# A change to a kernel

A Trainium2 kernel in raw Bass. Each change is traced through the code before it is run; then its result is given, and at the end why.

## The inputs

From the reference program:

~~~python
kernel_name = 'mk_metaformer_d1_conv_nhwc256_r2_303303'
~~~

The reference program's inputs, by name, type and shape:

~~~text
x: float32 [1, 64, 128, 128]
L0_conv_ln_w: float32 [64, 128, 128]
L0_conv_ln_b: float32 [64, 128, 128]
L0_conv_wq: float32 [128, 64]
L0_conv_wk: float32 [128, 64]
L0_conv_wv: float32 [128, 64]
L0_conv_wb: float32 [4, 64]
L0_conv_wg_w: float32 [128, 64]
L0_conv_wg_b: float32 [128]
L0_conv_wrep_w: float32 [64, 128]
L0_conv_wrep_b: float32 [64]
L0_ffn_Wg: float32 [128, 8]
L0_ffn_bg: float32 [8]
L0_ffn_W1: float32 [8, 128, 512]
L0_ffn_b1: float32 [8, 512]
L0_ffn_W2: float32 [8, 512, 128]
L0_ffn_b2: float32 [8, 128]
~~~

## The kernel

This version passes the check below. Parts that the changes do not touch are left out, as marked.

~~~python
from contextlib import ExitStack
import concourse.bass as bass
from concourse import mybir
P = 128
F32 = mybir.dt.float32
F32R = mybir.dt.float32r
F16 = mybir.dt.float16
I32 = mybir.dt.int32
ALU = mybir.AluOpType
ACT = mybir.ActivationFunctionType
AX_X = mybir.AxisListType.X
RSQRT_SEED = float(0x5F3759DF)
BIG = 3.0e38
class Chain:
    def __init__(self, engine, sem):
        self.engine, self.sem, self.count = engine, sem, 0
# ... lines 17 to 20 left out
def wait(engine, sem, value):
    if isinstance(value, int) and value <= 0:
        return
    engine.wait_ge(sem, value)
def rsqrt(nc, chain, y, v, a, b):
    seed_bits = a.bitcast(I32)
    chain.link(nc.vector.tensor_scalar(seed_bits, v.bitcast(I32), 1, None, ALU.arith_shift_right))
    chain.link(nc.vector.tensor_scalar(y.bitcast(I32), seed_bits, -1.0, RSQRT_SEED, ALU.mult, ALU.add))
    for _ in range(3):
# ... lines 30 to 32 left out
def build(nc, x, ln_w, ln_b, wq, wk, wv, wb, wg_w, wg_b, wrep_w, wrep_b, Wg, bg, W1, b1, W2, b2, out):
    _, C, H, W = x.shape
# ... lines 35 to 37 left out
    HALF = H // 2
    R = 4
    UNITS = H // R
    NQ = R * W
    ROWSTATS = 6
    CH = 4
    CR = HALF // CH
    E, _, HID = W1.shape
    HB = HID // P
    TOKENS = C * H
    TILE = 256
# ... lines 49 to 55 stand in the diff
        def sb(name, shape, dt=F32):
            return ctx.enter_context(nc.sbuf_tensor(name, shape, dt))
        def psum(name, shape=(P, 512), dt=F32):
            return ctx.enter_context(nc.psum_tensor(name, list(shape), dt))
        def sem(name):
            return ctx.enter_context(nc.semaphore(name))
        xt = sb("xt", [P, HALF, W])
        shared = sb("shared", [P, HALF, W])
        lnw_sb, lnb_sb = (shared[:, n * 2 * CR:(n + 1) * 2 * CR, :].rearrange("p (a r) w -> p a r w", a=2) for n in range(2))
        lnb_at = [lnb_sb[:, 0], lnb_sb[:, 1], lnw_sb[:, 0], lnw_sb[:, 1]]
        identity = sb("identity", [P, P])
# ... lines 67 to 76 left out
        xsq = sb("xsq", [P, 2 * CH])
# ... lines 78 to 81 left out
        ebits = sb("ebits", [P, 4], I32)
        ebits2 = sb("ebits2", [P, 4], I32)
# ... lines 84 to 93 left out
        wg_sb = sb("wg_sb", [P, E])
# ... lines 95 to 100 left out
        before = sb("before", [P, P])
        counts = sb("counts", [P, 2 * E])
        tiles_i = sb("tiles_i", [P, E], I32)
        tiles_f = [sb(f"tiles_f{k}", [P, E]) for k in range(3)]
        token_id = sb("token_id", [P, HALF])
        tile_no = sb("tile_no", [1, SLOT_TILES])
        tile_expert = sb("tile_expert", [1, SLOT_TILES])
        tile_cmp = sb("tile_cmp", [1, SLOT_TILES])
# ... lines 109 to 114 stand in the diff
        bgate_all = sb("bgate_all", [P, E])
        tiles_j = sb("tiles_j", [P, E], I32)
        first_row = sb("first_row", [P, E])
# ... lines 118 to 121 left out
        x1 = sba("x1", [P, HALF, W])
        wraw = sba("wraw", [P, 4, 2, C])
        w4h = sba("w4h", [P, 4, P], F32R)
        w4l = sba("w4l", [P, 2, 4, P], F32R)
        wrep_raw = sba("wrep_raw", [C, HC])
        wrep_ordered = sba("wrep_ordered", [C, HC])
# ... lines 128 to 133 left out
        bias_rows = sba("bias_rows", [2 * NH, HALF * W])
# ... lines 135 to 138 left out
        L = [sba(f"L{p}", [P, NH, R, P]) for p in range(2)]
        dve_square_junk = L[1][:].rearrange("p h i k -> p (h i k)")[:, 0:CR * W // 2]
        square_junk = L[0][:].rearrange("p h i k -> p (h i k)")[:, 0:CR * W // 2]
        lmin = [sba(f"lmin{p}", [P, NH * R]) for p in range(2)]
        ph = [sba(f"ph{p}", [P, NH * P], F16) for p in range(2)]
        pl = [sba(f"pl{p}", [P, NH * P], F16) for p in range(2)]
        vh = [sba(f"vh{p}", [P, R, NH, D + 1], F16) for p in range(2)]
        vl = [sba(f"vl{p}", [P, R, NH, D + 1], F16) for p in range(2)]
        gt = [sba(f"gt{p}", [P, R, HC]) for p in range(2)]
        turn = [sba(f"turn{k}", [P, 1]) for k in range(2)]
        rden = [sba(f"rden{k}", [P, 2, NH]) for k in range(2)]
        on = [sba(f"on{k}", [P, 2, HC]) for k in range(2)]
        og = [sba(f"og{p}", [P, R, HC]) for p in range(2)]
# ... lines 152 to 155 left out
        def sbm(name, shape, dt=F32):
            return ctx.enter_context(nc.sbuf_tensor(name, shape, dt))
        pay = sbm("pay", [P, HALF, ROW])
        w_h = [sbm(f"w{n}_h", [P, E, HB, P], F16) for n in (1, 2)]
# ... lines 160 to 167 stand in the diff
        r_a = sbm("r_a", [P, HALF, E])
        r_b = sbm("r_b", [P, HALF, E])
        oh = [sbm(f"oh{k}", [P, HALF, E]) for k in range(2)]
        picked = sbm("picked", [P, HALF, E])
        top = [sbm(f"top{k}", [P, HALF]) for k in range(2)]
        key = sbm("key", [P, HALF])
        gate_e = sbm("gate_e", [P, HALF])
# ... lines 175 to 190 stand in the diff
        B = psum("B")
        AB = [A, B]
        x_in = [sem(f"x_in{c}") for c in range(CH)]
# ... lines 194 to 196 left out
        const_ready = sem("const_ready")
# ... lines 198 to 251 left out
        blanked = sem("blanked")
        xn_ready = sem("xn_ready")
        staged = sem("staged")
        stage_T = sem("stage_T")
        xnT_ready = sem("xnT_ready")
        lg_full = sem("lg_full")
# ... lines 258 to 260 left out
        gate_exp = sem("gate_exp")
        totals_ready = sem("totals_ready")
        totals_summed = sem("totals_summed")
# ... lines 264 to 282 stand in the diff
        y_added = sem("y_added")
        stored = sem("stored")
        xv = x[0].rearrange("c (f i) j -> f c i j", f=2)
# ... lines 286 to 289 left out
        def chunk(c):
            return slice(c * CR, (c + 1) * CR)
# ... lines 292 to 294 left out
        def attention_steps(step, engine):
            for s in range(FIRST):
                step(s, s % 2)
            with engine.Fori(FIRST // 2, UNITS // 2) as g:
                step(2 * g, 0)
                step(2 * g + 1, 1)
            for s in range(UNITS, LAST):
                step(s, s % 2)
        def unit(s, p, delay, operation, *args):
            u = s - delay
            if not isinstance(u, int) or 0 <= u < UNITS:
                operation(u, (p + delay) % 2, *args)
        def rows(u, p):
            if isinstance(u, int):
                return slice((u // 2) * R, (u // 2) * R + R)
            g0 = (u - p) * (R // 2)
            return bass.ds(g0, R)
        BODY = 8
        LOOPS = (5, 45, 77)
        def tile_steps(engine, step, extra=None):
# ... lines 315 to 337 stand in the diff
        def group_steps(engine, step):
            for s in range(4):
                step(s, s % 2)
            with engine.Fori(2, GROUPS // 2) as g:
                step(2 * g, 0)
                step(2 * g + 1, 1)
            for s in range(GROUPS, GROUPS + 2):
                step(s, s % 2)
        def group(s, p, delay, operation):
            g = s - delay
            if not isinstance(g, int) or 0 <= g < GROUPS:
                operation(g, (p + delay) % 2)
        def row_statistics(first, stop):
            for i in range(first, stop):
                last = nc.vector.bn_stats(rowstat[:, i, :], xt[:, i, :])
            return last
        def row_scales(chain, k, eps):
# ... lines 355 to 361 left out
            chain.link(nc.vector.scalar_tensor_tensor(var[:, k], tmp_b[:, k], 1.0 / W, tmp_a[:, k], ALU.mult, ALU.add))
            chain.link(nc.vector.tensor_scalar(rstd2[:, k], var[:, k], eps, None, ALU.add))
            rsqrt(nc, chain, rstd[:, k], rstd2[:, k], tmp_a[:, k], tmp_b[:, k])
        def power_of_two(chain, scale, square, bits, bits2):
            chain.link(nc.vector.tensor_scalar(bits, square.bitcast(I32), 23, None, ALU.arith_shift_right))
# ... lines 367 to 369 left out
            chain.link(nc.vector.tensor_scalar(scale.bitcast(I32), bits2, 23, None, ALU.arith_shift_left))
        @block.sync
        def _(sp):
            for c in range(CH):
                for f in range(2):
                    sp.dma_start(xt[f * C:(f + 1) * C, chunk(c), :], xv[f, :, chunk(c), :]).then_inc(x_in[c], 16)
                if c == 0:
                    for n, w in enumerate((wq, wk, wv, wg_w)):
                        for f in range(2):
                            sp.dma_start(wraw[:, n, f, :], w).then_inc(w_in, 16)
            for f in range(2):
                sp.dma_start(brep[f * C:(f + 1) * C, :], wrep_b.rearrange("(c o) -> c o", o=1)).then_inc(w_in, 16)
            sp.dma_start(wrep_raw[:], wrep_w).then_inc(w_in, 16)
            sp.dma_start(bgrow[:], wg_b.rearrange("(o c) -> o c", o=1)).then_inc(w_in, 16)
            for n in range(2):
                sp.wait_ge(bias_copied, (n + 1) * HALF // R // 2)
                some = slice(n * HALF // 2, (n + 1) * HALF // 2)
                for f in range(2):
                    for h in range(NH):
                        sp.dma_start(biasN[f * C + some.start:f * C + some.stop, h, :],
                                     bias_rows[f * NH + h:f * NH + h + 1, :].rearrange(
                                         "o (i k) -> o i k", i=HALF)[:, some, :]).then_inc(bias_in, 16)
            sp.wait_ge(x1_ready, CH)
            sp.dma_start(w_raw[0][:].rearrange("p a r w -> p (a r w)").rearrange("p (e h) -> p e h", e=E),
                         W1.rearrange("e d h -> d e h")).then_inc(ffn_in, 16)
            sp.dma_start(w_raw[1][:].rearrange("p a r w -> p (a r w)").rearrange("p (e b d) -> p e b d", e=E, b=HB),
                         W2.rearrange("e (b p) d -> p e b d", p=P)).then_inc(ffn_in, 16)
            for e in range(E):
                sp.dma_start(b1_sb[:, e, :], b1[e].rearrange("(b p) -> p b", p=P),
                             allow_slow_non_contiguous=True).then_inc(small_in, 16)
            sp.dma_start(b2_row[:], b2.rearrange("(o e) d -> o (e d)", o=1)).then_inc(small_in, 16)
            sp.dma_start(wg_sb[:], Wg).then_inc(small_in, 16)
# ... lines 402 to 437 stand in the diff
                    sp.dma_start(shared[f * C:(f + 1) * C, chunk(c), :], outputs_v[1][f, :, chunk(c), :]).then_inc(y_in[c], 16)
            for c in range(CH):
                sp.wait_ge(y_added, c + 1)
                for f in range(2):
                    sp.dma_start(outv[f, :, chunk(c), :], xt[f * C:(f + 1) * C, chunk(c), :]).then_inc(stored, 16)
            sp.wait_ge(stored, 32 * CH)
        @block.gpsimd
        def _(pool):
            chain = Chain(pool, pool_step)
            chain.link(nc.gpsimd.memset(identity[:], 0.0))
            chain.link(nc.gpsimd.affine_select(out=identity[:], in_=identity[:], compare_op=ALU.not_equal, fill=1.0,
                                               base=0, pattern=[[-1, P]], channel_multiplier=1))
            chain.link(nc.gpsimd.memset(wb_sb[:], 0.0))
            for f in range(2):
                pool.dma_start(wb_sb[f * C:(f + 1) * C, f * NH:(f + 1) * NH], wb.rearrange("h c -> c h"),
                               allow_slow_non_contiguous=True).then_inc(wb_in, 16)
# ... lines 454 to 459 left out
            for e in range(E):
                chain.link(nc.gpsimd.memset(order8[:, e:e + 1], float(E - e)))
            chain.link(nc.gpsimd.memset(before[:], 1.0))
            chain.link(nc.gpsimd.affine_select(out=before[:], in_=before[:], compare_op=ALU.is_gt, fill=0.0, base=0,
                                               pattern=[[1, P]], channel_multiplier=-1))
            for f in range(2):
                chain.link(nc.gpsimd.iota(token_id[f * C:(f + 1) * C, :], [[1, HALF]], base=f * HALF,
                                          channel_multiplier=H, allow_small_or_imprecise_dtypes=True))
# ... lines 468 to 474 stand in the diff
                    nc.gpsimd.tensor_copy(xf[:].rearrange("p (r w) -> p r w", w=W), x1[:, rows(u, 0), :]).then_inc(xf_ready, 1)
            def low_x(u, p):
                hi = slice(p * C, (p + 1) * C)
                lo = slice((1 - p) * C, (2 - p) * C)
                pool.wait_ge(xs_high, u + 1)
                wait(pool, og_ready, 2 * (u - 2))
                nc.gpsimd.tensor_tensor(xs[p][lo], xf[hi], xs[p][hi], ALU.subtract).then_inc(xs_ready, 1)
            def gate(u, p, half):
                pool.wait_ge(norm_done, 2 * u + half + 1)
                if half == 0:
                    wait(pool, ogt_full, u - 1)
                    pool.wait_ge(xs_ready, min(u + 3, UNITS) if isinstance(u, int) else u + 3)
# ... lines 487 to 490 left out
            def step(s, p):
                unit(s, p, 0, copy_x1)
                unit(s, p, 3, gate, 0)
                unit(s, p, 3, gate, 1)
# ... lines 495 to 512 stand in the diff
            pool.wait_ge(meta_ready, 2)
            due = [LEAD + (HALF - LEAD) * t // (SLOT_TILES - 8) for t in range(SLOT_TILES)]
# ... lines 515 to 525 stand in the diff
                if c >= 2:
                    act.wait_ge(lnw_used, c - 1)
                for f in range(2):
                    act.dma_start(lnw_sb[f * C:(f + 1) * C, c % 2], lwv[f, :, chunk(c), :]).then_inc(lnw_in[c % 2], 16)
                if c < 2:
                    for f in range(2):
                        act.dma_start(lnb_sb[f * C:(f + 1) * C, c % 2], lbv[f, :, chunk(c), :]).then_inc(lnb_in[c % 2], 16)
            chain = Chain(act, act_step)
            act.wait_ge(w_in, 12 * 16)
            nc.scalar.activation(wrep_ordered[:].rearrange("o (h c) -> o h c", h=NH),
                                 wrep_raw[:].rearrange("o (c h) -> o h c", h=NH), ACT.Copy).then_inc(wrep_reordered, 1)
            for n in range(3):
                chain.link(nc.scalar.activation(square_junk[:, 0:C], wraw[:, n, 0, :], ACT.Square,
                                                accum_out=sums[:, n:n + 1]))
            for c in range(2, CH):
                act.wait_ge(lnw_used, c + 1)
                for f in range(2):
                    act.dma_start(lnb_at[c][f * C:(f + 1) * C], lbv[f, :, chunk(c), :]).then_inc(lnb_in[c % 2], 16)
            for c in range(CH):
                act.wait_ge(x1_ready, c + 1)
                for k in range(2 if c < CH // 2 else 0):
                    last = nc.scalar.activation(square_junk.rearrange("p (r w) -> p r w", w=W),
                                                x1[:, c * CR + k * CR // 2:c * CR + (k + 1) * CR // 2, :],
                                                ACT.Square, accum_out=xsq[:, 2 * c + k:2 * c + k + 1])
                    if c == CH // 2 - 1 and k == 1:
# ... lines 551 to 553 left out
                for n in range(c * (CR // R), (c + 1) * (CR // R)):
                    act.wait_ge(bias_done, n + 1)
                    nc.scalar.activation(bias_rows[:, n * NQ:(n + 1) * NQ], S[n % 4][0:2 * NH, :], ACT.Copy).then_inc(bias_copied, 1)
            def high_x(u, p):
                act.wait_ge(xf_ready, (u - p) // 2 + 1)
                wait(act, vg_full, 2 * (u - 1))
                hi = slice(p * C, (p + 1) * C)
                nc.scalar.activation(xs[p][hi], xf[hi], ACT.Copy).then_inc(xs_high, 1)
            def high_qk(u, p, n):
                act.wait_ge(qk_full, 2 * u + n + 1)
                if n == 0:
                    wait(act, s_full, 2 * (u - 1))
                nc.scalar.activation(qk[n][0][p][:], A[:], ACT.Copy).then_inc(qk_high, 1)
            def gate_and_high_v(u, p, half):
                act.wait_ge(vg_full, 2 * u + half + 1)
                wait(act, og_ready, 2 * (u - 2) + half + 1)
                av = A[:].rearrange("p (r s c) -> p r s c", r=2, s=2)
                nc.scalar.activation(gt[p][:, 2 * half:2 * half + 2, :], av[:, :, 1, :], ACT.Tanh, scale=0.5)
                nc.scalar.activation(vh[p][:, 2 * half:2 * half + 2, :, 0:D],
                                     av[:, :, 0, :].rearrange("p r (h d) -> p r h d", d=D), ACT.Copy).then_inc(vg_high, 1)
            def high_p(u, p, i):
                act.wait_ge(pt_full, 4 * u + i + 1)
                wait(act, pv_done, 4 * u + i - 1)
                nc.scalar.activation(ph[i % 2][:], PT[i % 2][:], ACT.Copy).then_inc(ph_ready, 1)
            def exponentials(u, p, h):
                act.wait_ge(logits_ready, 4 * u + h + 1)
                for i in range(R):
                    last = nc.scalar.activation(L[p][:, h, i, :], L[p][:, h, i, :], ACT.Exp, scale=-1.0,
                                                bias=lmin[p][:, h * R + i:h * R + i + 1])
                last.then_inc(exp_done, 1)
            def high_og(u, p):
                act.wait_ge(ogt_full, u + 1)
                wait(act, oproj_done, u)
                nc.scalar.activation(ogT_h[:], B[:], ACT.Copy).then_inc(ogt_high, 1)
            def step(s, p):
                unit(s, p, 2, exponentials, 3)
                unit(s, p, 1, gate_and_high_v, 0)
                unit(s, p, 2, high_p, 0)
                unit(s, p, 0, high_x)
                unit(s, p, 2, high_p, 1)
                unit(s, p, 1, gate_and_high_v, 1)
                unit(s, p, 3, high_og)
                unit(s, p, 1, exponentials, 0)
                unit(s, p, 0, high_qk, 0)
                unit(s, p, 1, exponentials, 1)
                unit(s, p, 0, high_qk, 1)
                unit(s, p, 2, high_p, 2)
                unit(s, p, 2, high_p, 3)
                unit(s, p, 1, exponentials, 2)
            attention_steps(step, act)
# ... lines 604 to 614 stand in the diff
                nc.scalar.activation(lgT[p], S[p][0:E, :], ACT.Copy).then_inc(lgT_ready, 1)
            def step(s, p):
                group(s, p, 0, stage_rows)
                group(s, p, 1, copy_transposed)
                group(s, p, 2, copy_logits)
            group_steps(act, step)
# ... lines 621 to 630 left out
                else:
                    last.then_inc(wsq_ready, 1)
            act.wait_ge(hscale_ready, 1)
# ... lines 634 to 641 stand in the diff
                    nc.scalar.activation(fx_h[p][:], AB[p][:, 0:TILE], ACT.Copy).then_inc(fx_high, 1)
                if first:
                    t, p = s, q
                    e = expert_of(act, b1_at, s, HB)
                    for pair in range(2):
                        act.wait_ge(h_full, 2 * t + pair + 1)
                        for k in range(2):
                            b = 2 * pair + k
                            last = nc.scalar.activation(hf[p][:, b, :], S[2 * p + pair][:, k * TILE:(k + 1) * TILE], ACT.Gelu,
# ... lines 651 to 662 stand in the diff
            tile_steps(act, tile_step)
        @block.vector
        def _(dve):
            chain = Chain(dve, dve_step)
            for c in range(CH):
                loaded = range(c, c + 1) if c < CH - 2 else range(c, CH) if c == CH - 2 else range(0)
# ... lines 669 to 674 left out
                k = chunk(c)
# ... lines 676 to 684 left out
            dve.wait_ge(const_ready, 1)
# ... lines 686 to 693 left out
            dve.wait_ge(lnw_used, CH)
            for c in range(CH):
                k = chunk(c)
# ... lines 697 to 699 left out
            dve.wait_ge(x1_ready, CH)
            for k in range(CH, 2 * CH):
                half = x1[:, k * CR // 2:(k + 1) * CR // 2, :].rearrange("p r w -> p (r w)")
                chain.link(nc.vector.tensor_tensor_reduce(
                    dve_square_junk, half, half, scale=1.0, scalar=0.0, op0=ALU.mult, op1=ALU.add,
# ... lines 705 to 712 left out
            chain.link(nc.vector.tensor_scalar(bias_scale[:], scales[:, 0:1], scales[:, 1:2], float(D) ** 0.5, ALU.mult, ALU.mult))
# ... lines 714 to 742 left out
            def low_p(u, p, i):
                dve.wait_ge(ph_ready, 4 * u + i + 1)
                nc.vector.tensor_tensor(pl[i % 2][:], PT[i % 2][:], ph[i % 2][:], ALU.subtract).then_inc(pl_ready, 1)
            def logits(u, p, h):
                if h % 2 == 0:
                    dve.wait_ge(s_full, 2 * u + h // 2 + 1)
                    if h == 0:
                        wait(dve, pt_full, 4 * (u - 1))
                    nc.vector.memset(turn[h // 2][:], 0.0)
                for i in range(R):
                    last = nc.vector.tensor_tensor_reduce(
                        out=L[p][:, h, i, :], in0=S[h][:, i * P:(i + 1) * P], in1=biasN[:, h, :],
                        scale=logit_scale[:, 0:1], scalar=BIG, op0=ALU.add, op1=ALU.min,
                        accum_out=lmin[p][:, h * R + i:h * R + i + 1])
                last.then_inc(logits_ready, 1)
            def normalise(u, p, half):
                dve.wait_ge(pv_done, 4 * u + 2 * half + 2)
                ov = B[:, 0:2 * NH * (D + 1)].rearrange("p (r h d) -> p r h d", r=2, h=NH)
                wait(dve, og_ready, 2 * u + half - 1)
                nc.vector.reciprocal(rden[half][:], ov[:, :, :, D]).then_inc(rden_ready, 1)
                dve.wait_ge(rden_ready, 2 * u + half + 1)
                nc.vector.tensor_tensor(on[half][:].rearrange("p r (h d) -> p r h d", d=D), ov[:, :, :, 0:D],
                                        rden[half][:].unsqueeze(3).broadcast_to([P, 2, NH, D]), ALU.mult).then_inc(norm_done, 1)
# ... lines 766 to 773 left out
            def step(s, p):
                unit(s, p, 1, logits, 1)
                unit(s, p, 2, low_p, 0)
                unit(s, p, 2, low_p, 1)
                unit(s, p, 1, low_v, 1)
                unit(s, p, 3, low_og)
                unit(s, p, 1, logits, 2)
                unit(s, p, 0, low_qk, 0)
                unit(s, p, 3, residual)
                unit(s, p, 1, logits, 3)
                unit(s, p, 0, low_qk, 1)
                unit(s, p, 2, normalise, 0)
                unit(s, p, 2, low_p, 2)
                unit(s, p, 2, low_p, 3)
                unit(s, p, 0, logits, 0)
                unit(s, p, 2, normalise, 1)
                unit(s, p, 0, low_v, 0)
# ... lines 791 to 812 left out
            dve.wait_ge(const_ready, 1)
# ... lines 814 to 817 left out
            for k in range(2):
                chain.link(nc.vector.tensor_reduce(top[k][:], lg[:], AX_X, ALU.max))
                chain.link(nc.vector.tensor_tensor(r_a[:], lg[:], spread(top[k][:]), ALU.is_equal))
                chain.link(nc.vector.tensor_tensor(r_b[:], r_a[:], order8[:].unsqueeze(1).broadcast_to(rows_e), ALU.mult))
# ... lines 822 to 826 left out
            def route(k):
# ... lines 828 to 834 left out
                assert src is picked
# ... lines 836 to 840 left out
                chain.link(nc.vector.tensor_scalar(tiles_i[:], counts[:, E:2 * E], float(TILE - 1), None, ALU.add))
                chain.link(nc.vector.tensor_scalar(tiles_j[:], tiles_i[:], TILE.bit_length() - 1, None, ALU.arith_shift_right))
# ... lines 843 to 850 left out
                chain.link(nc.vector.scalar_tensor_tensor(first_row2[:], first_row[:], float(TILE), counts[:, 0:E], ALU.mult, ALU.add))
                chain.link(nc.vector.tensor_tensor(r_b[:], r_b[:], first_row2[:].unsqueeze(1).broadcast_to(rows_e), ALU.add))
# ... lines 853 to 856 left out
            def expert_table(k, inclusive):
# ... lines 858 to 861 left out
                mine = slice(k * SLOT_TILES, (k + 1) * SLOT_TILES)
                chain.link(nc.vector.tensor_scalar(w_at[:, mine], tile_expert[:], float(HID), None, ALU.mult))
                nc.vector.tensor_scalar(b1_at[:, mine], tile_expert[:], float(HB), None, ALU.mult).then_inc(table_ready, 1)
                dve.wait_ge(table_ready, k + 1)
            inclusive = route(0)
            dve.wait_ge(gate_exp, 1)
            chain.link(nc.vector.tensor_scalar(key[:], gate_e[:], 1.0, None, ALU.add))
# ... lines 869 to 875 stand in the diff
            chain.link(nc.vector.tensor_copy(gstat[:, 0:2], A[:, 0:2]))
            chain.link(nc.vector.tensor_scalar(gstat[:, 3:4], gstat[:, 0:1], float(4 * W), 1e-12, ALU.mult, ALU.add))
            chain.link(nc.vector.tensor_scalar(gstat[:, 4:6], gstat[:, 0:2], 1e-12, None, ALU.max))
# ... lines 879 to 892 left out
            for n in range(2):
                dve.wait_ge(w_high, n + 1)
                nc.vector.scalar_tensor_tensor(w_l[n][:].rearrange("p e b d -> p (e b d)"),
                                               w_raw[n][:].rearrange("p a r w -> p (a r w)"), hscale[:, n:n + 1],
# ... lines 897 to 914 stand in the diff
                        b = slice(2 * pair, 2 * pair + 2)
                        dve.wait_ge(gelu_done, 2 * t + pair + 1)
                        nc.vector.tensor_scalar(hh[p][:, b, :], hf[p][:, b, :], hscale[:, 2:3], None, ALU.mult).then_inc(hh_ready, 1)
                        dve.wait_ge(hh_ready, 2 * t + pair + 1)
                        nc.vector.scalar_tensor_tensor(hl[p][:, b, :], hf[p][:, b, :], hscale[:, 2:3], hh[p][:, b, :],
                                                       ALU.mult, ALU.subtract).then_inc(hl_ready, 1)
            dve.wait_ge(table_ready, 2)
            def add_first(g, j):
                if j == 0:
                    dve.wait_ge(y0_in, 32 * g + 32)
                k = bass.ds(g * CR + j * R, R)
                nc.vector.scalar_tensor_tensor(xt[:, k, :], shared[:, k, :], y_scale[:, 0:1], xt[:, k, :],
                                               ALU.mult, ALU.add).then_inc(y0_added, 1)
            tile_steps(dve, tile_step, add_first)
            dve.wait_ge(y0_added, HALF // R)
            for c in range(CH):
                dve.wait_ge(y_in[c], 32)
                nc.vector.scalar_tensor_tensor(xt[:, chunk(c), :], shared[:, chunk(c), :], y_scale[:, 0:1], xt[:, chunk(c), :],
                                               ALU.mult, ALU.add).then_inc(y_added, 1)
        @block.tensor
        def _(pe):
            pe.wait_ge(const_ready, 1)
            pe.wait_ge(w_in, 12 * 16)
            for n in range(4):
                last = nc.tensor.transpose(PT[0][:, n * P:(n + 1) * P], wraw[:, n].rearrange("o f c -> o (f c)"), identity[:])
            last.then_inc(w_transposed, 1)
            pe.wait_ge(wrep_reordered, 1)
            nc.tensor.transpose(PT[1][:, 0:C], wrep_ordered[:], identity[0:C, 0:C]).then_inc(wrep_transposed, 1)
# ... lines 943 to 945 left out
            for n in range(HALF // R):
                if n % (CR // R) == 0:
                    pe.wait_ge(x1_ready, n // (CR // R) + 1)
                if n == HALF // R - 3:
                    pe.wait_ge(sums_ready, 1)
                    nc.tensor.matmul(B[:, 0:4], ones[:], sums[:, 0:4], start=True, stop=True).then_inc(squares_summed, 1)
                wait(pe, bias_copied, n - 3)
                nc.tensor.matmul(S[n % 4][0:2 * NH, :], wb_sb[:], x1[:, n * R:(n + 1) * R, :].rearrange("p r w -> p (r w)"),
                                 start=True, stop=True).then_inc(bias_done, 1)
            pe.wait_ge(weights_ready, 1)
            def project_qk(u, p, n):
                if n == 0:
                    wait(pe, vg_low, 2 * u)
# ... lines 959 to 979 left out
            def scores(u, p, pair):
                if pair == 0:
                    pe.wait_ge(qk_low, 2 * u + 2)
                wait(pe, logits_ready, 4 * (u - 1) + 2 * pair + 2)
# ... lines 984 to 991 left out
            def transpose_p(u, p, i):
                if i == 0:
                    pe.wait_ge(exp_done, 4 * u + 4)
                wait(pe, pl_ready, 4 * u + i - 1)
# ... lines 996 to 998 left out
            def values(u, p, i):
# ... lines 1000 to 1002 left out
                if i == 0:
                    wait(pe, res_done, u)
# ... lines 1005 to 1014 left out
            def transpose_og(u, p):
                pe.wait_ge(og_ready, 2 * u + 2)
                for i in range(R):
                    last = nc.tensor.transpose(B[:, i * P:(i + 1) * P], og[p][:, i, :], identity[:])
# ... lines 1019 to 1024 left out
            def step(s, p):
                unit(s, p, 0, project_qk, 0)
                unit(s, p, 2, transpose_p, 2)
                unit(s, p, 3, project_out)
                unit(s, p, 0, project_qk, 1)
                unit(s, p, 2, values, 0)
                unit(s, p, 2, transpose_p, 3)
                unit(s, p, 2, values, 1)
                unit(s, p, 0, scores, 0)
                unit(s, p, 2, values, 2)
                unit(s, p, 0, project_vg, 0)
                unit(s, p, 2, values, 3)
                unit(s, p, 1, transpose_p, 0)
                unit(s, p, 1, transpose_p, 1)
                unit(s, p, 0, project_vg, 1)
                unit(s, p, 2, transpose_og)
                unit(s, p, 0, scores, 1)
            attention_steps(step, pe)
# ... lines 1043 to 1045 left out
            def transpose_rows(g, p):
                pe.wait_ge(staged, g + 1)
                wait(pe, xnT_ready, g - 1)
                for i in range(R):
                    last = nc.tensor.transpose(PT[p][:, i * P:(i + 1) * P], stage[p][:, i, :], identity[:])
                last.then_inc(stage_T, 1)
# ... lines 1052 to 1058 stand in the diff
                    last = nc.tensor.matmul(S[2][:, bass.ds(g * (R * E) + i * E, E)], lgT[p][:, i * P:(i + 1) * P],
                                            identity[0:E, 0:E], start=True, stop=True)
                last.then_inc(lg_T, 1)
            def step(s, p):
                group(s, p, 0, transpose_rows)
                group(s, p, 1, gate_logits)
                group(s, p, 2, transpose_logits)
            group_steps(pe, step)
# ... lines 1067 to 1069 left out
                nc.tensor.matmul(B[:, E:2 * E], ones[:], picked[:, HALF - 1, :], start=True, stop=True).then_inc(totals_summed, 1)
            pe.wait_ge(wsq_ready, 1)
            nc.tensor.matmul(A[:, 0:2], ones[:], wsq[:], start=True, stop=True).then_inc(wsq_summed, 1)
            pe.wait_ge(b1_summing, 1)
# ... lines 1074 to 1087 stand in the diff
                    e_first = expert_of(pe, w_at, s, HID)
                    pe.wait_ge(fx_ready, t + 1)
                    for pair in range(2):
                        for k in range(2):
                            dst = S[2 * p + pair][:, k * TILE:(k + 1) * TILE]
                            block_at = bass.ds(e_first + (2 * pair + k) * P, P)
                            nc.tensor.matmul(dst, w1_h[:, block_at], fx_h[p][:], start=True, stop=False)
                            nc.tensor.matmul(dst, w1_h[:, block_at], fx_l[p][:], start=False, stop=False)
                            last = nc.tensor.matmul(dst, w1_l[:, block_at], fx_h[p][:], start=False, stop=True)
                        last.then_inc(h_full, 1)
                if second:
                    t, p = s - 1, 1 - q
                    if e_second is None:
                        e_second = expert_of(pe, w_at, s - 1, HID)
                    wait(pe, y_ready, t - 1)
                    for k in range(2):
                        nc.tensor.matmul(PT[p][:, 0:2 * P].rearrange("p (k d) -> p k d", k=2), ones_x[:],
                                         b2_flat[0:1, bass.ds(e_second + k * P, P)].unsqueeze(1).broadcast_to([1, 2, P]),
                                         start=k == 0, stop=False, skip_group_check=True)
                    pe.wait_ge(hl_ready, 2 * t + 2)
                    for b in range(HB):
                        block_at = bass.ds(e_second + b * P, P)
                        for h_part, w_part in ((hh, w2_h), (hl, w2_h), (hh, w2_l)):
                            for k in range(2):
                                last = nc.tensor.matmul(PT[p][:, k * P:(k + 1) * P], h_part[p][:, b, k * P:(k + 1) * P],
                                                        w_part[:, block_at], start=False,
                                                        stop=b == HB - 1 and w_part is w2_l, skip_group_check=True)
                    last.then_inc(y_full, 1)
                return e_first
            pe.wait_ge(table_ready, 2)
            pe.wait_ge(w_split, 2)
            tile_steps(pe, tile_step)
# ... lines 1120 to 1122 left out
def kernel(**inputs):
# ... lines 1124 to 1128 left out
    for name in INPUTS:
        a = np.ascontiguousarray(inputs[name])
        arrays[f"in_{name}"] = a
        args.append(nc.dram_tensor(f"in_{name}", a.shape, mybir.dt.from_np(a.dtype), kind="ExternalInput").ap())
    out = nc.dram_tensor("out", list(inputs["x"].shape), F32, kind="ExternalOutput").ap()
# ... lines 1134 to 1136 left out
~~~

## The check

Each version is built for the chip and then run in the instruction-level simulator with its race detector on. The run must end, and the outputs must be finite and agree with the reference within bounds. A version can fail by a data race, a semaphore race, a deadlock, NaN or inf, wrong values, a read of memory that it has not written, or a refusal by the build. The simulator fills memory that was never written with NaN and refuses most reads of bytes that still belong to an earlier tile.

## Change 1, to the kernel above

~~~diff
--- before.py
+++ after.py
@@ -49,7 +49,8 @@
     SLOT_TILES = TOKENS // TILE + E - 1
     TILES = 2 * SLOT_TILES
     ROW = W + 4
-    NOWHERE = 1 << 20
+    IN_BUFS = 8
+    YO_BUFS = 4
     WPIECE = E * HID // UNITS
     assert W == P and H == P and 2 * C == P and HC == P and UNITS % 2 == 0
     with ExitStack() as ctx:
@@ -109,6 +110,7 @@
         w_at = sb("w_at", [1, TILES], I32)
         b1_at = sb("b1_at", [1, TILES], I32)
         blank = sb("blank", [P, ROW])
+        dump_place = sb("dump_place", [P, SLOT_TILES * TILE // P], I32)
         b1_flat = b1_sb[:].rearrange("p e b -> p (e b)")
         b1_sq = sb("b1_sq", [P, E * HB])
         b1_sum = sb("b1_sum", [P, 1])
@@ -160,8 +162,11 @@
         w_l = [sbm(f"w{n}_l", [P, E, HB, P], F16) for n in (1, 2)]
         b2_parts = sbm("b2_parts", [1, E, HB, P], F32R)
         ones_x = sbm("ones_x", [1, P], F32R)
-        stage = [sbm(f"stage{p}", [P, R, P]) for p in range(2)]
-        xnT = [sbm(f"xnT{p}", [P, R * P]) for p in range(2)]
+        rows_all = sbm("rows_all", [P, IN_BUFS, 2, ROW])
+        rows_in = [rows_all[:, b] for b in range(IN_BUFS)]
+        rows_flat = rows_all[:].rearrange("p b k w -> p (b k w)")
+        stage = [rows_flat[:, p * R * P:(p + 1) * R * P].rearrange("p (r w) -> p r w", r=R) for p in range(2)]
+        xnT = [rows_flat[:, (2 + p) * R * P:(3 + p) * R * P] for p in range(2)]
         hf = [sbm(f"hf{p}", [P, HB, TILE]) for p in range(2)]
         lgT = [hf[p][0:E].rearrange("p b t -> p (b t)")[:, 0:R * P] for p in range(2)]
         lg = sbm("lg", [P, HALF, E])
@@ -175,16 +180,15 @@
         weight = [sbm(f"weight{k}", [P, HALF]) for k in range(2)]
         posf = sbm("posf", [P, HALF])
         pos = [sbm(f"pos{k}", [P, HALF], I32) for k in range(2)]
-        rows_in = [sbm(f"rows_in{p}", [P, 2, ROW]) for p in range(2)]
         fx_h = [sbm(f"fx_h{p}", [P, TILE], F16) for p in range(2)]
         fx_l = [sbm(f"fx_l{p}", [P, TILE], F16) for p in range(2)]
         hh = [sbm(f"hh{p}", [P, HB, TILE], F16) for p in range(2)]
         hl = [sbm(f"hl{p}", [P, HB, TILE], F16) for p in range(2)]
-        meta = sbm("meta", [P, TILES, 2, 2])
-        yidx = [sbm(f"yidx{p}", [P, 2], I32) for p in range(2)]
-        yo = [sbm(f"yo{p}", [P, 2, P]) for p in range(2)]
+        yo = [sbm(f"yo{b}", [P, 2, P]) for b in range(YO_BUFS)]
+        pay_place = pay[:].bitcast(I32)[:, :, W + 1]
+        row_place = [r.bitcast(I32) for r in rows_in]
         routed = [nc.dram_tensor(f"routed{k}", [SLOT_TILES * TILE, ROW], F32, kind="Internal").ap() for k in range(2)]
-        expert_out = [nc.dram_tensor(f"expert_out{k}", [TOKENS + TILES, W], F32, kind="Internal").ap() for k in range(2)]
+        expert_out = [nc.dram_tensor(f"expert_out{k}", [TOKENS + SLOT_TILES * TILE, W], F32, kind="Internal").ap() for k in range(2)]
         S = [psum(f"S{h}") for h in range(NH)]
         PT = [psum(f"PT{i}") for i in range(2)]
         A = psum("A")
@@ -264,19 +268,17 @@
         meta_ready = sem("meta_ready")
         scattered = [sem(f"scattered{k}") for k in range(2)]
         table_ready = sem("table_ready")
-        rows_loaded = [sem(f"rows_loaded{p}") for p in range(2)]
+        rows_loaded = [sem(f"rows_loaded{b}") for b in range(IN_BUFS)]
         fxT_full = sem("fxT_full")
         fx_high = sem("fx_high")
         fx_ready = sem("fx_ready")
         h_full = sem("h_full")
         gelu_done = sem("gelu_done")
-        meta_kept = sem("meta_kept")
         hh_ready = sem("hh_ready")
         hl_ready = sem("hl_ready")
         y_full = sem("y_full")
         y_ready = sem("y_ready")
-        yidx_ready = sem("yidx_ready")
-        y_sent = [sem(f"y_sent{p}") for p in range(2)]
+        y_sent = [sem(f"y_sent{b}") for b in range(YO_BUFS)]
         y0_in = sem("y0_in")
         y0_added = sem("y0_added")
         y_in = [sem(f"y_in{c}") for c in range(CH)]
@@ -315,23 +317,25 @@
             assert LOOPS[2] == TILES - 1 and all((b - a) % BODY == 0 for a, b in zip(LOOPS, LOOPS[1:]))
             e = None
             for s in range(-1, LOOPS[0]):
-                e = step(s, s % 2, e)
+                e = step(s, s % BODY, e)
             for n in range(2):
                 with engine.Fori(0, (LOOPS[n + 1] - LOOPS[n]) // BODY) as g:
                     e = None
                     for k in range(BODY):
-                        e = step(BODY * g + LOOPS[n] + k, (LOOPS[n] + k) % 2, e)
+                        e = step(BODY * g + LOOPS[n] + k, (LOOPS[n] + k) % BODY, e)
                         if n == 1 and extra and k % 2:
                             extra(g, k // 2)
             e = None
             for s in range(LOOPS[2], TILES + 2):
-                e = step(s, s % 2, e)
+                e = step(s, s % BODY, e)
         def tile_stages(s):
             if not isinstance(s, int):
                 return True, True, True, True
             return s + 1 < TILES, 0 <= s < TILES, 1 <= s <= TILES, s >= 2
         def tile_at(t):
             return slice(t, t + 1) if isinstance(t, int) else bass.ds(t, 1)
+        def sent_count(b, t):
+            return 32 * ((t - b) // YO_BUFS + 1) if t >= b else 0
         def expert_of(engine, table, t, step):
             return engine.value_load(table[0:1, tile_at(t)], min_val=0, max_val=(E - 1) * step)
         GROUPS = HALF // R
@@ -402,36 +406,37 @@
             sp.dma_start(bgate_row[:], bg.rearrange("(o e) -> o e", o=1)).then_inc(small_in, 16)
             sp.wait_ge(const_ready, 1)
             for k in range(2):
-                sp.dma_start(routed[k].rearrange("(n p) w -> p n w", p=P),
-                             blank[:].unsqueeze(1).broadcast_to([P, SLOT_TILES * TILE // P, ROW])).then_inc(blanked, 16)
+                empty = routed[k].rearrange("(n p) w -> p n w", p=P)
+                sp.dma_start(empty[:, :, 0:W + 1],
+                             blank[:, 0:W + 1].unsqueeze(1).broadcast_to([P, SLOT_TILES * TILE // P, W + 1])).then_inc(blanked, 16)
+                sp.dma_start(empty[:, :, W + 1:W + 2].bitcast(I32), dump_place[:].unsqueeze(2),
+                             allow_slow_non_contiguous=True).then_inc(blanked, 16)
+                sp.dma_start(empty[:, :, W + 2:ROW],
+                             blank[:, W + 2:ROW].unsqueeze(1).broadcast_to([P, SLOT_TILES * TILE // P, 2])).then_inc(blanked, 16)
             routed_v = [r.rearrange("(t k p) w -> t p k w", k=2, p=P) for r in routed]
             outputs_v = [e[0:TOKENS].rearrange("(c f i) w -> f c i w", f=2, i=HALF) for e in expert_out]
-            def load_rows(t, p, slot):
-                wait(sp, meta_kept, t - 1)
-                sp.dma_start(rows_in[p][:], routed_v[slot][t - slot * SLOT_TILES]).then_inc(rows_loaded[p], 16)
-            def load_pairs(first, stop, slot):
-                with sp.Fori(first // 2, stop // 2) as g:
-                    load_rows(2 * g, 0, slot)
-                    load_rows(2 * g + 1, 1, slot)
-            assert SLOT_TILES % 2 == 1
-            LATER = SLOT_TILES + 7
+            def sent_through(t):
+                for b in range(YO_BUFS):
+                    wait(sp, y_sent[b], sent_count(b, t))
+            def load_rows(t):
+                slot, n = divmod(t, SLOT_TILES)
+                wait(sp, y_sent[t % YO_BUFS], sent_count(t % YO_BUFS, t - IN_BUFS))
+                sp.dma_start(rows_in[t % IN_BUFS], routed_v[slot][n]).then_inc(rows_loaded[t % IN_BUFS], 16)
+            LATER = SLOT_TILES + IN_BUFS
             sp.wait_ge(scattered[0], 16 * HALF)
-            load_rows(0, 0, 0)
-            load_rows(1, 1, 0)
-            load_pairs(2, SLOT_TILES - 1, 0)
-            load_rows(SLOT_TILES - 1, 0, 0)
+            for t in range(SLOT_TILES):
+                load_rows(t)
             sp.wait_ge(scattered[1], 16 * HALF)
-            load_rows(SLOT_TILES, 1, 1)
-            load_pairs(SLOT_TILES + 1, LATER, 1)
-            for p in range(2):
-                sp.wait_ge(y_sent[p], 32 * ((SLOT_TILES + 1 - p) // 2))
+            for t in range(SLOT_TILES, LATER):
+                load_rows(t)
+            sent_through(SLOT_TILES - 1)
             for n in range(2 * CH):
                 c, f = divmod(n, 2)
                 sp.dma_start(shared[f * C:(f + 1) * C, chunk(c), :], outputs_v[0][f, :, chunk(c), :]).then_inc(y0_in, 16)
-                load_rows(LATER + n, n % 2, 1)
-            load_pairs(LATER + 2 * CH, TILES, 1)
-            for p in range(2):
-                sp.wait_ge(y_sent[p], 32 * (TILES // 2))
+                load_rows(LATER + n)
+            for t in range(LATER + 2 * CH, TILES):
+                load_rows(t)
+            sent_through(TILES - 1)
             sp.wait_ge(y0_added, HALF // R)
             for c in range(CH):
                 for f in range(2):
@@ -468,7 +473,8 @@
             chain.link(nc.gpsimd.iota(tile_no[:], [[1, SLOT_TILES]], base=0, channel_multiplier=0,
                                       allow_small_or_imprecise_dtypes=True))
             chain.link(nc.gpsimd.memset(blank[:], 0.0))
-            nc.gpsimd.memset(blank[:, W + 1:W + 2], float(NOWHERE)).then_inc(const_ready, 1)
+            nc.gpsimd.iota(dump_place[:], [[P, SLOT_TILES * TILE // P]], base=TOKENS,
+                           channel_multiplier=1).then_inc(const_ready, 1)
             def copy_x1(u, p):
                 if p == 0:
                     wait(pool, xs_ready, u)
@@ -495,18 +501,17 @@
                 unit(s, p, 0, low_x)
             pool.wait_ge(x1_ready, CH)
             attention_steps(step, pool)
-            pool.wait_ge(blanked, 32)
+            pool.wait_ge(blanked, 96)
             def scatter_rows(k, i):
                 pool.indirect_dma_start(routed[k], bass.IndirectOffsetOnAxis(ap=pos[k][:, i:i + 1], axis=0),
                                         pay[:, i, :], None).then_inc(scattered[k], 16)
-            def send_rows(t, p, slot):
-                pool.wait_ge(yidx_ready, t + 1)
+            def send_rows(t):
                 pool.wait_ge(y_ready, t + 1)
-                last_place = TOKENS - 1 + t
                 for k in range(2):
                     pool.indirect_dma_start(
-                        expert_out[slot], bass.IndirectOffsetOnAxis(ap=yidx[p][:, k:k + 1], axis=0),
-                        yo[p][:, k, :], None, bounds_check=last_place, oob_is_err=False).then_inc(y_sent[p], 16)
+                        expert_out[t // SLOT_TILES],
+                        bass.IndirectOffsetOnAxis(ap=row_place[t % IN_BUFS][:, k, W + 1:W + 2], axis=0),
+                        yo[t % YO_BUFS][:, k, :], None).then_inc(y_sent[t % YO_BUFS], 16)
             pool.wait_ge(meta_ready, 1)
             for i in range(HALF):
                 scatter_rows(0, i)
@@ -515,11 +520,9 @@
             for t in range(SLOT_TILES):
                 for i in range(due[t - 1] if t else 0, min(HALF, due[t])):
                     scatter_rows(1, i)
-                send_rows(t, t % 2, 0)
-            send_rows(SLOT_TILES, 1, 1)
-            with pool.Fori((SLOT_TILES + 1) // 2, SLOT_TILES) as g:
-                send_rows(2 * g, 0, 1)
-                send_rows(2 * g + 1, 1, 1)
+                send_rows(t)
+            for t in range(SLOT_TILES, TILES):
+                send_rows(t)
         @block.scalar
         def _(act):
             for c in range(CH):
@@ -604,11 +607,11 @@
             def stage_rows(g, p):
                 act.wait_ge(xn_ready, g + 1)
                 wait(act, stage_T, g - 1)
-                nc.scalar.activation(stage[p][:], pay[:, bass.ds(g * R, R), 0:W], ACT.Copy).then_inc(staged, 1)
+                nc.scalar.activation(stage[p], pay[:, bass.ds(g * R, R), 0:W], ACT.Copy).then_inc(staged, 1)
             def copy_transposed(g, p):
                 act.wait_ge(stage_T, g + 1)
                 wait(act, lg_full, g - 1)
-                nc.scalar.activation(xnT[p][:], PT[p][:], ACT.Copy).then_inc(xnT_ready, 1)
+                nc.scalar.activation(xnT[p], PT[p][:], ACT.Copy).then_inc(xnT_ready, 1)
             def copy_logits(g, p):
                 act.wait_ge(lg_full, g + 1)
                 wait(act, lg_T, g - 1)
@@ -634,8 +637,9 @@
             for n in range(2):
                 nc.scalar.activation(w_h[n][:].rearrange("p e b d -> p (e b d)"), w_raw[n][:].rearrange("p a r w -> p (a r w)"),
                                      ACT.Copy, scale=hscale[:, n:n + 1]).then_inc(w_high, 1)
-            def tile_step(s, q, _=None):
+            def tile_step(s, m, _=None):
                 tokens, first, second, weighting = tile_stages(s)
+                q = m % 2
                 if tokens:
                     t, p = s + 1, 1 - q
                     act.wait_ge(fxT_full, t + 1)
@@ -651,12 +655,12 @@
                                                         scale=inv_hscale[:, 0:1], bias=b1_flat[:, bass.ds(e + b, 1)])
                         last.then_inc(gelu_done, 1)
                 if weighting:
-                    t, p = s - 2, q
-                    wait(act, y_sent[p], (t // 2) * 32 if isinstance(t, int) else (t - p) * 16)
+                    t, p, b = s - 2, q, (m - 2) % YO_BUFS
+                    wait(act, y_sent[b], sent_count(b, t - YO_BUFS) if isinstance(t, int) else (t - b) * (32 // YO_BUFS))
                     act.wait_ge(y_full, t + 1)
                     for k in range(2):
-                        last = nc.scalar.activation(yo[p][:, k, :], PT[p][:, k * P:(k + 1) * P], ACT.Copy,
-                                                    scale=meta[:, tile_at(t), k, 0:1])
+                        last = nc.scalar.activation(yo[b][:, k, :], PT[p][:, k * P:(k + 1) * P], ACT.Copy,
+                                                    scale=rows_in[(m - 2) % IN_BUFS][:, k, W:W + 1])
                     last.then_inc(y_ready, 1)
             act.wait_ge(table_ready, 2)
             act.wait_ge(small_in, 16 * (E + 3))
@@ -869,7 +873,7 @@
             chain.link(nc.vector.reciprocal(weight[0][:], key[:]))
             chain.link(nc.vector.tensor_tensor(weight[1][:], gate_e[:], weight[0][:], ALU.mult))
             chain.link(nc.vector.tensor_copy(pay[:, :, W], weight[0][:]))
-            nc.vector.tensor_copy(pay[:, :, W + 1], token_id[:]).then_inc(meta_ready, 1)
+            nc.vector.tensor_copy(pay_place, token_id[:]).then_inc(meta_ready, 1)
             expert_table(0, inclusive)
             expert_table(1, route(1))
             dve.wait_ge(wsq_summed, 1)
@@ -897,18 +901,13 @@
                                                w_h[n][:].rearrange("p e b d -> p (e b d)"), ALU.mult, ALU.subtract).then_inc(w_split, 1)
             dve.wait_ge(scattered[0], 16 * HALF)
             nc.vector.tensor_copy(pay[:, :, W], weight[1][:]).then_inc(meta_ready, 1)
-            def tile_step(s, q, _=None):
+            def tile_step(s, m, _=None):
                 tokens, first, second, weighting = tile_stages(s)
+                q = m % 2
                 if tokens:
                     t, p = s + 1, 1 - q
                     dve.wait_ge(fx_high, t + 1)
                     nc.vector.tensor_tensor(fx_l[p][:], AB[p][:, 0:TILE], fx_h[p][:], ALU.subtract).then_inc(fx_ready, 1)
-                    nc.vector.tensor_copy(meta[:, tile_at(t), :, :], rows_in[p][:, :, W:W + 2].unsqueeze(1)).then_inc(meta_kept, 1)
-                if weighting:
-                    t, p = s - 2, q
-                    wait(dve, y_sent[p], (t // 2) * 32 if isinstance(t, int) else (t - p) * 16)
-                    dve.wait_ge(meta_kept, t + 1)
-                    nc.vector.tensor_copy(yidx[p][:].unsqueeze(1), meta[:, tile_at(t), :, 1]).then_inc(yidx_ready, 1)
                 if first:
                     t, p = s, q
                     for pair in range(2):
@@ -1052,7 +1051,7 @@
             def gate_logits(g, p):
                 pe.wait_ge(xnT_ready, g + 1)
                 wait(pe, lgT_ready, g - 1)
-                nc.tensor.matmul(S[p][0:E, :], wg_sb[:], xnT[p][:], start=True, stop=True).then_inc(lg_full, 1)
+                nc.tensor.matmul(S[p][0:E, :], wg_sb[:], xnT[p], start=True, stop=True).then_inc(lg_full, 1)
             def transpose_logits(g, p):
                 pe.wait_ge(lgT_ready, g + 1)
                 for i in range(R):
@@ -1074,14 +1073,15 @@
             nc.tensor.matmul(B[:, 0:1], ones[:], b1_sum[:], start=True, stop=True).then_inc(b1_summed, 1)
             b2_flat = b2_parts[:].rearrange("o e b d -> o (e b d)")
             w1_h, w1_l, w2_h, w2_l = (w[:].rearrange("p e b d -> p (e b d)") for w in (w_h[0], w_l[0], w_h[1], w_l[1]))
-            def tile_step(s, q, e_second=None):
+            def tile_step(s, m, e_second=None):
                 tokens, first, second, weighting = tile_stages(s)
+                q = m % 2
                 e_first = None
                 if tokens:
-                    t, p = s + 1, 1 - q
-                    pe.wait_ge(rows_loaded[p], 16 * (t // 2 + 1) if isinstance(t, int) else (t - p) * 8 + 16)
+                    t, p, b = s + 1, 1 - q, (m + 1) % IN_BUFS
+                    pe.wait_ge(rows_loaded[b], 16 * (t // IN_BUFS + 1) if isinstance(t, int) else (t - b) * (16 // IN_BUFS) + 16)
                     for k in range(2):
-                        last = nc.tensor.transpose(AB[p][:, k * P:(k + 1) * P], rows_in[p][:, k, 0:W], identity[:])
+                        last = nc.tensor.transpose(AB[p][:, k * P:(k + 1) * P], rows_in[b][:, k, 0:W], identity[:])
                     last.then_inc(fxT_full, 1)
                 if first:
                     t, p = s, q
~~~

### Trace

1. Hunks in order.
- Constants: `NOWHERE` goes, `IN_BUFS = 8` and `YO_BUFS = 4` come.
- `dump_place` [P, 78] int32 is added.
- `stage` and `xnT` become views of `rows_all`, and `rows_in` has eight slots.
- `meta` and `yidx` go, `yo` has four slots, `pay_place` and `row_place` are int32 views, and `expert_out` grows.
- Semaphores: eight `rows_loaded`, four `y_sent`; `meta_kept` and `yidx_ready` go.
- `tile_steps` passes s % 8; `sent_count` is new.
- SP blanks `routed` with three DMAs per slot and unrolls its loads.
- Pool writes `dump_place`, waits for 96, and sends with indices taken from `rows_in`.
- ACT scales by `rows_in` and writes `yo[b]`.
- DVE writes the place as an integer and drops two blocks.
- PE takes the slot from m.

2. Sizes. LOOPS[2] = 77 gives TILES 78 and SLOT_TILES 39, so E = 8; TOKENS = 8192 and ROW = 132. In the sbm group, 4096 + 4096 + 2112 + 1248 + 16 + 2048 = 13616 bytes become 8448 + 4096 = 12544. `dump_place` costs 312 bytes elsewhere. The full total needs lines that are left out, and the growth is small. `rows_flat` holds 8 * 264 = 2112 elements, and the four views end at 2048, so they fit.

3. Can a row load land on `stage` or `xnT` while these are in use? The first load follows `sp.wait_ge(scattered[0], 16 * HALF)`. Those scatters follow `meta_ready`, which DVE raises after the routing that reads `lg`. The logits come from PE's `transpose_logits`, behind every `transpose_rows` and `gate_logits` on PE, where matmuls complete in program order. ACT's writes to both views were waited on by PE. The view is free by then. The DVE lines that fetch the logits are left out.

4. Blanking. The columns are 0:129, 129:130 and 130:132: disjoint and together 132. Six DMAs give 96, and `pool.wait_ge(blanked, 96)` asks for all of them. The middle one has [P, 78, 1] int32 on both sides, without a cast, which an SP DMA may not do. It has 9984 four-byte runs, 624 per engine over 16, far below 65,535. `dump_place` is written by the iota that raises `const_ready`, and `blank` was chained before it. The column of `blank` that lost its memset holds 0.0 and is not read.

5. Places. The iota gives 8192 + 128n + p, and `empty` maps row 128n + p to the same [p, n]. The highest is 8192 + 9983 = 18175, and `expert_out` has 8192 + 9984 = 18176 rows. Does any send name a row twice? Each padding row has its own dump row and real rows have distinct tokens, so no. Dropping `bounds_check` leaves nothing out of bounds.

6. Format. `pay_place` is an int32 destination for `tensor_copy` from float `token_id`, at most 8191, so whole integers are stored. The scatter, the load and the index view `row_place` move or read the same bits without conversion. Slot 1 changes only column W, so the place survives. The transposes read `0:W`, never the integer column. The index is [P, 1] int32, as `yidx` supplied. Padding weight is column W of `blank`, 0.0.

7. Slot arithmetic. At s = -1, m = 7: t = 0, p = 0, b = 0, and PE waits for 16. At s = 5, m = 5: t = 6, b = 6, wait (6-6)*2+16 = 16. At s = 45, m = 5: t = 46, b = 6, wait 96, the sixth load of slot 6 (6, 14, ..., 46). At s = 76, m = 4: t = 77, b = 5, wait 160, the tenth of slot 5. These agree.

ACT at s = 5 has t = 3, b = 3 and waits for 0. At s = 45, t = 43, b = 3, the wait is 320, ten tiles 3 to 39. At s = 79, m = 7, t = 77, b = 1: `sent_count(1, 73)` = 32*19 = 608, tiles 1 to 73. Each is the previous user of that `yo`.

8. Reuse of `rows_in`. `load_rows(8)` waits for `y_sent[0]` at 32, so tile 0 is sent. `load_rows(47)` waits for `y_sent[3]` at `sent_count(3, 39)` = 320, tile 39 sent. `load_rows(77)` waits for tile 69. Sending follows `y_ready`, which follows ACT's last read of column W, which follows `y_full` and so PE's transposes. The send also reads the index, and its completion is what SP waits on. All three readers are behind the wait.

9. May a count be met by different increments? A DMA count is safe when the next transfer on that semaphore starts after the wait's target has landed. Tile t+4's sends need `y_ready`, which ACT raises after waiting for tile t's 32 on the same `y_sent[b]`. The two sends of one tile are only awaited together. For `rows_loaded[b]`, load t+8 follows the send of t, after PE's wait. Both are ordered. `y0_in` has several SP transfers on one counter, and the removed `meta_kept` waits ordered none of their completions, so that exposure is not altered.

10. Deadlock. ACT weights tile t in step t+2, after handling tile t+3, so a send needs loads through t+3. SP has t+7 issued before it waits for t. At `scattered[1]`, loads reach 38; `due[31]` is HALF, so Pool needs only tile 30 sent, hence load 33. At `sent_through(38)` loads reach 46 and 41 is needed. Its counts are 10, 10, 10 and 9 tiles for b = 0 to 3, covering 0 to 38.

DVE in `add_first` at s = 46 needs two `shared` loads, between which SP needs tile 39 sent. That happens with ACT's step 41, before DVE's block. At s = 54 it needs `load_rows(49)`, hence tile 41. No cycle appears.

11. Removed DVE work. Does anything rest on its `y_sent` or `meta_kept` waits? `fx_h` and `fx_l` of t are written after `fxT_full` at t+1; PE issues that transpose after the matmuls of t-2. AB reuse is held by PE's `fx_ready` wait for t-2. `hh` of t follows `gelu_done`, which follows h matmuls issued after the second matmuls of t-2. PT is held by `wait(pe, y_ready, t - 1)`. These stand without the removed lines.

12. Pool's new read of `rows_in` has no direct `rows_loaded` wait. It is covered through PE's wait, `y_full`, ACT and `y_ready`. The final SP reads follow `sent_through(77)`: 20, 20, 19 and 19 tiles, 78 in all.

13. Weighing. No fault was found. The riskiest new access is the send taking its index directly from `rows_in`; `wait(sp, y_sent[t % YO_BUFS], sent_count(t % YO_BUFS, t - IN_BUFS))` closes it against overwriting. What remains open is hidden lines: the layout shared with attention, and possible uses of removed names. The forecast is a pass.

Verdict before the run: it passes the check (chance of passing: 85 in 100).

### Result

The version failed with a semaphore race.

~~~text
SemaphoreRace: DVE (I-9333) waits for semaphore $201 y0_in >= 32, which can be met by SP (I-206) (incremented it to 32) and also by SP (I-215) (incremented it to 80): on hardware the wait may pass after either.
~~~

## Trying a fix

DVE's I-9333 is `dve.wait_ge(y0_in, 32 * g + 32)` at g = 0, meant for the first two SP transfers; I-206 is the second. I-215 brings 16 * 5 = 80, so it is the fifth, n = 4. Step 9 called this exposure unaltered. But `load_rows(49)`, before n = 4, formerly waited for `meta_kept` 48, hence for tile 47, whose load was issued after I-206. The new `wait(sp, y_sent[t % YO_BUFS], sent_count(t % YO_BUFS, t - IN_BUFS))` asks only for tile 41, so even that link is gone. DVE waits after step 46, and no send that SP awaits in this loop needs that step. A repair can order each chunk's transfers after the completions that earlier waits count. SP can wait on `y0_in`; separate semaphores would not suit the register `g`.

~~~diff
--- before.py
+++ after.py
@@ -433,4 +433,6 @@
             for n in range(2 * CH):
                 c, f = divmod(n, 2)
+                if f == 0:
+                    wait(sp, y0_in, 32 * c)
                 sp.dma_start(shared[f * C:(f + 1) * C, chunk(c), :], outputs_v[0][f, :, chunk(c), :]).then_inc(y0_in, 16)
                 load_rows(LATER + n)
~~~

SP now waits for 32, 64 and 96 before chunks 1, 2 and 3. At each wait exactly that many increments have been issued, so no other can meet it, and every later one is ordered after those DVE counts. SP waits only for its own transfers, so no deadlock is added, and no space or semaphore is used. The remaining risk is a second fault hidden by this message, in the slots or in left-out lines. Chance of passing: 86 in 100.

The patched version passed the check.

The run confirms that the patched version passes; it was not run on a chip. The SP waits on `y0_in` cure the fault and give up overlap between chunks' transfers, and row loads queued behind a wait are held too. Untrue is "no send that SP awaits in this loop needs that step": `load_rows(53)` awaits tile 45, whose weighting follows ACT's `h_full` wait for tile 47, hence DVE's `fx_ready` from step 46. `load_rows(54)`, after the last transfer, awaits tile 46 and so needs DVE's step 47, which lies behind the first `add_first` wait; no load between the transfers does. The link named for n = 4 also needs a correction: `LATER` grew from 46 to 47, so in the new code `load_rows(50)`, not `load_rows(49)`, stands before n = 4, and it asks for tile 42. The load of tile 42 was issued before I-206, so the link is gone all the same.

## Why change 1 failed

An increment that a wait does not count is safe if it is ordered after that wait or after the counted increments. The Trainium skill's DMA page says that in-flight DMAs sharing a semaphore can fill each other's count, so a chip could read rows of `shared` that have not landed. Before the change, the fifth transfer, which the message names, followed `load_rows(49)` and so the landing of tile 47's load, which SP had issued behind the two counted transfers. The sixth followed `load_rows(50)`, needing `meta_kept` 49 from step 47, after DVE's first wait.

The trace in hindsight. Step 9 went wrong. It named the place, then said "the removed `meta_kept` waits ordered none of their completions, so that exposure is not altered". It left out that `LATER` grew from 46 to 47, which puts tile 47's load, needed by DVE's step 46, in front of the second `y0_in` transfer instead of behind it. The patched version issues no third before those two have landed.

Step 10 counted the same loop correctly: tile 39 between the first two `shared` loads, and `load_rows(49)`, hence tile 41, before the fourth transfer, which DVE needs at s = 54. It asked only whether enough loads can be issued, not how many too many, so the run-ahead was never counted.

To carry over. When a change removes a wait on the consumer's own progress, count how many DMAs on one shared semaphore the issuer can now start while the consumer sits at its first threshold, since one of their increments that is not ordered after the counted ones may fill that count.
